# Tensor engine schedule of the layer-1 attention token pipeline: QKV, weighting and score products as separate stages

A Trainium2 kernel in raw Bass, reviewed for correctness before it was run.

## The reference

~~~python
import numpy as np
import jax
import jax.numpy as jnp
def _softmax(x, axis=-1):
    return jax.nn.softmax(x, axis=axis)
def _gelu(x):
    return jax.nn.gelu(x, approximate=True)
def _silu(x):
    return jax.nn.silu(x)
def _sigmoid(x):
    return jax.nn.sigmoid(x)
def _layernorm(x, axis=-1, eps=1e-05):
    m = jnp.mean(x, axis=axis, keepdims=True)
    v = jnp.var(x, axis=axis, keepdims=True)
    return (x - m) / jnp.sqrt(v + eps)
def _scatter_add(tgt, idx, src, axis=0):
    return tgt.at[idx].add(src)
def _segment_sum(src, seg, n):
    return jax.ops.segment_sum(src, seg, n)
kernel_name = 'mk_adaln_d2_jaxref_r4_f7faf7'
def setup_inputs(seed: int=0):
    np.random.seed(seed)
    _w = jnp.asarray
    def _L0_attn_setup():
        import jax, jax.numpy as jnp
        import numpy as np
        B, T, C = (4, 1024, 256)
        H = 16
        D = C // H
        EPS = 1e-06
        def _phi(x):
            return jax.nn.elu(x) + 1.0
        key = jax.random.key(seed)
        k1, k2, k3 = jax.random.split(key, 3)
        x = jax.random.normal(k1, (B, T, C), dtype=jnp.float32)
        Wqkv = jax.random.normal(k2, (3 * C, C), dtype=jnp.float32) * (1.0 / np.sqrt(C))
        Wproj = jax.random.normal(k3, (C, C), dtype=jnp.float32) * (1.0 / np.sqrt(C))
        bproj = jnp.zeros((C,), dtype=jnp.float32)
        return {'x': x, 'Wqkv': Wqkv, 'Wproj': Wproj, 'bproj': bproj}
    _L0_attn_in = _L0_attn_setup()
    def _L0_ffn_setup():
        import jax, jax.numpy as jnp
        import numpy as np
        E, D, F = (8, 256, 1024)
        B, S = (4, 512)
        def _layernorm(x, g, b, eps=1e-05):
            mu = jnp.mean(x, axis=-1, keepdims=True)
            var = jnp.var(x, axis=-1, keepdims=True)
            return (x - mu) * jax.lax.rsqrt(var + eps) * g + b
        key = jax.random.key(seed)
        ks = jax.random.split(key, 5)
        return {'input_features': jax.random.normal(ks[0], (B, S, D), jnp.float32), 'centroids': jax.random.normal(ks[1], (E, D), jnp.float32) * 0.1, 'ln_g': jnp.ones((E, D), jnp.float32), 'ln_b': jnp.zeros((E, D), jnp.float32), 'w1': jax.random.normal(ks[2], (E, F, D), jnp.float32) * (1.0 / np.sqrt(D).astype(np.float32)), 'b1': jnp.zeros((E, F), jnp.float32), 'w2': jax.random.normal(ks[3], (E, D, F), jnp.float32) * (1.0 / np.sqrt(F).astype(np.float32)), 'b2': jnp.zeros((E, D), jnp.float32)}
    _L0_ffn_in = _L0_ffn_setup()
    _L0_c = _w((lambda *s: np.random.randn(*s).astype(np.float32) * 0.05)(8, 256))
    _L0_wmod = _w((lambda *s: np.random.randn(*s).astype(np.float32) * 0.05)(256, 6 * 256) * 256 ** (-0.5))
    def _L1_attn_setup():
        import jax, jax.numpy as jnp
        import numpy as np
        import math
        B, S, DM, H = (4, 1024, 256, 16)
        HD = DM // H
        key = jax.random.key(seed)
        ks = jax.random.split(key, 5)
        def xavier(k, shape):
            bound = math.sqrt(6.0 / (shape[0] + shape[1]))
            return jax.random.uniform(k, shape, jnp.float32, -bound, bound)
        return {'x': jax.random.normal(ks[0], (B, S, DM), jnp.float32), 'Wq': xavier(ks[1], (DM, DM)), 'Wk': xavier(ks[2], (DM, DM)), 'Wv': xavier(ks[3], (DM, DM)), 'Wfc': xavier(ks[4], (DM, DM))}
    _L1_attn_in = _L1_attn_setup()
    def _L1_ffn_setup():
        import jax, jax.numpy as jnp
        import numpy as np
        key = jax.random.key(seed)
        k0, k1, k2, k3 = jax.random.split(key, 4)
        B, S, D, F, E = (8, 512, 256, 512, 8)
        x = jax.random.normal(k0, (B, S, D), dtype=jnp.float32)
        Wg = jax.random.normal(k1, (D, E), dtype=jnp.float32) * 0.02
        W1 = jax.random.normal(k2, (E, D, F), dtype=jnp.float32) * 0.02
        W2 = jax.random.normal(k3, (E, F, D), dtype=jnp.float32) * 0.02
        return {'x': x, 'Wg': Wg, 'W1': W1, 'W2': W2}
    _L1_ffn_in = _L1_ffn_setup()
    _L1_c = _w((lambda *s: np.random.randn(*s).astype(np.float32) * 0.05)(8, 256))
    _L1_wmod = _w((lambda *s: np.random.randn(*s).astype(np.float32) * 0.05)(256, 6 * 256) * 256 ** (-0.5))
    _d = {'L0_attn_x': _L0_attn_in['x'], 'L0_attn_Wqkv': _L0_attn_in['Wqkv'], 'L0_attn_Wproj': _L0_attn_in['Wproj'], 'L0_attn_bproj': _L0_attn_in['bproj'], 'L0_ffn_centroids': _L0_ffn_in['centroids'], 'L0_ffn_ln_g': _L0_ffn_in['ln_g'], 'L0_ffn_ln_b': _L0_ffn_in['ln_b'], 'L0_ffn_w1': _L0_ffn_in['w1'], 'L0_ffn_b1': _L0_ffn_in['b1'], 'L0_ffn_w2': _L0_ffn_in['w2'], 'L0_ffn_b2': _L0_ffn_in['b2'], 'L0_c': _L0_c, 'L0_wmod': _L0_wmod, 'L1_attn_Wq': _L1_attn_in['Wq'], 'L1_attn_Wk': _L1_attn_in['Wk'], 'L1_attn_Wv': _L1_attn_in['Wv'], 'L1_attn_Wfc': _L1_attn_in['Wfc'], 'L1_ffn_Wg': _L1_ffn_in['Wg'], 'L1_ffn_W1': _L1_ffn_in['W1'], 'L1_ffn_W2': _L1_ffn_in['W2'], 'L1_c': _L1_c, 'L1_wmod': _L1_wmod}
    _x0 = _d['L0_attn_x']
    _d['L0_attn_x'] = jax.random.normal(jax.random.fold_in(jax.random.key(seed), 1), (8, 512, 256), dtype=_x0.dtype)
    del _x0
    return _d
def reference(L0_attn_x, L0_attn_Wqkv, L0_attn_Wproj, L0_attn_bproj, L0_ffn_centroids, L0_ffn_ln_g, L0_ffn_ln_b, L0_ffn_w1, L0_ffn_b1, L0_ffn_w2, L0_ffn_b2, L0_c, L0_wmod, L1_attn_Wq, L1_attn_Wk, L1_attn_Wv, L1_attn_Wfc, L1_ffn_Wg, L1_ffn_W1, L1_ffn_W2, L1_c, L1_wmod):
    def _L0_attn_ref(x, Wqkv, Wproj, bproj):
        import jax, jax.numpy as jnp
        import numpy as np
        B, T, C = (4, 1024, 256)
        H = 16
        D = C // H
        EPS = 1e-06
        def _phi(x):
            return jax.nn.elu(x) + 1.0
        b, t, c = x.shape
        qkv = jnp.einsum('btc,ec->bte', x, Wqkv)
        qkv = qkv.reshape(b, t, 3, H, D)
        q, k, v = (qkv[:, :, 0], qkv[:, :, 1], qkv[:, :, 2])
        q = _phi(q)
        k = _phi(k)
        kv = jnp.einsum('bnhd,bnhm->bhdm', k, v)
        k_sum = k.sum(axis=1)
        out = jnp.einsum('bnhd,bhdm->bnhm', q, kv)
        normalizer = jnp.einsum('bnhd,bhd->bnh', q, k_sum) + EPS
        out = out / normalizer[..., None]
        out = out.reshape(b, t, c)
        out = jnp.einsum('btc,oc->bto', out, Wproj) + bproj
        return out
    def _L0_ffn_ref(input_features, centroids, ln_g, ln_b, w1, b1, w2, b2):
        import jax, jax.numpy as jnp
        import numpy as np
        E, D, F = (8, 256, 1024)
        B, S = (4, 512)
        def _layernorm(x, g, b, eps=1e-05):
            mu = jnp.mean(x, axis=-1, keepdims=True)
            var = jnp.var(x, axis=-1, keepdims=True)
            return (x - mu) * jax.lax.rsqrt(var + eps) * g + b
        Bf, Sf, Df = input_features.shape
        x = input_features.reshape(-1, Df)
        aff = x @ centroids.T
        assign = jnp.argmax(aff, axis=1)
        order = jnp.argsort(assign)
        xs = x[order]
        es = assign[order]
        alpha = jax.nn.sigmoid(jnp.take_along_axis(aff[order], es[:, None], axis=1))
        nE = centroids.shape[0]
        y = jnp.zeros_like(xs)
        for e in range(nE):
            h = _layernorm(xs, ln_g[e], ln_b[e])
            h = jax.nn.relu(h @ w1[e].T + b1[e])
            ye = xs + h @ w2[e].T + b2[e]
            y = y + jnp.where((es == e)[:, None], ye, 0.0)
        out_sorted = alpha * y + (1.0 - alpha) * xs
        inv = jnp.argsort(order)
        return out_sorted[inv].reshape(Bf, Sf, Df)
    def _L1_attn_ref(x, Wq, Wk, Wv, Wfc):
        import jax, jax.numpy as jnp
        import numpy as np
        import math
        B, S, DM, H = (4, 1024, 256, 16)
        HD = DM // H
        b, s, dm = x.shape
        h, hd = (H, dm // H)
        Q = (x @ Wq.T).reshape(b, s, h, hd)
        K = (x @ Wk.T).reshape(b, s, h, hd)
        V = (x @ Wv.T).reshape(b, s, h, hd)
        scores = jnp.einsum('bshd,bstd->bsht', Q, K) / math.sqrt(hd)
        attn = jax.nn.softmax(scores, axis=-1)
        out = jnp.einsum('bsht,bstd->bshd', attn, V).reshape(b, s, dm)
        return out @ Wfc.T
    def _L1_ffn_ref(x, Wg, W1, W2):
        import jax, jax.numpy as jnp
        import numpy as np
        B, S, D = x.shape
        E = Wg.shape[1]
        T = B * S
        cap = max(1, T // E)
        xt = x.reshape(T, D)
        logits = xt @ Wg
        probs = jax.nn.softmax(logits, axis=-1)
        pT = probs.T
        _, top_idx = jax.lax.top_k(pT, cap)
        sel = jnp.zeros((E, T), dtype=bool).at[jnp.arange(E)[:, None], top_idx].set(True)
        masked = jnp.where(sel, pT, -jnp.inf)
        assigned = sel.any(axis=0)
        tok2exp = jnp.where(assigned, jnp.argmax(masked, axis=0), jnp.argmax(pT, axis=0))
        weights = jnp.take_along_axis(probs, tok2exp[:, None], axis=1)[:, 0]
        out = jnp.zeros_like(xt)
        for e in range(E):
            gate = jnp.where(tok2exp == e, weights, 0.0)
            h = jax.nn.gelu(xt @ W1[e], approximate=False) @ W2[e]
            out = out + gate[:, None] * h
        return out.reshape(B, S, D)
    x = L0_attn_x
    mod = (_silu(L0_c) @ L0_wmod).reshape(L0_c.shape[0], 6, 1, -1)
    sa, ca, ga, sb, cb, gb = (mod[:, 0], mod[:, 1], mod[:, 2], mod[:, 3], mod[:, 4], mod[:, 5])
    ga = (2 * (ga >= 0) - 1) * jnp.maximum(jnp.abs(ga), 0.25)
    gb = (2 * (gb >= 0) - 1) * jnp.maximum(jnp.abs(gb), 0.25)
    h = _layernorm(x, axis=-1) * (1 + ca) + sa
    x = x + ga * _L0_attn_ref(h, L0_attn_Wqkv, L0_attn_Wproj, L0_attn_bproj)
    h = _layernorm(x, axis=-1) * (1 + cb) + sb
    x = x + gb * _L0_ffn_ref(h, L0_ffn_centroids, L0_ffn_ln_g, L0_ffn_ln_b, L0_ffn_w1, L0_ffn_b1, L0_ffn_w2, L0_ffn_b2)
    mod = (_silu(L1_c) @ L1_wmod).reshape(L1_c.shape[0], 6, 1, -1)
    sa, ca, ga, sb, cb, gb = (mod[:, 0], mod[:, 1], mod[:, 2], mod[:, 3], mod[:, 4], mod[:, 5])
    ga = (2 * (ga >= 0) - 1) * jnp.maximum(jnp.abs(ga), 0.25)
    gb = (2 * (gb >= 0) - 1) * jnp.maximum(jnp.abs(gb), 0.25)
    h = _layernorm(x, axis=-1) * (1 + ca) + sa
    x = x + ga * _L1_attn_ref(h, L1_attn_Wq, L1_attn_Wk, L1_attn_Wv, L1_attn_Wfc)
    h = _layernorm(x, axis=-1) * (1 + cb) + sb
    x = x + gb * _L1_ffn_ref(h, L1_ffn_Wg, L1_ffn_W1, L1_ffn_W2)
    return x
_drawn_inputs = setup_inputs
def setup_inputs(seed=0):
    import zlib
    import numpy as np
    out = dict(_drawn_inputs(seed))
    spreads = {'L0_attn_bproj': (0.0, 0.1),
     'L0_ffn_ln_g': (1.0, 0.2),
     'L0_ffn_ln_b': (0.0, 0.536),
     'L0_ffn_b1': (0.0, 0.53),
     'L0_ffn_b2': (0.0, 0.372)}
    factors = {'L1_ffn_Wg': 8.0, 'L1_ffn_W1': 8.0, 'L1_ffn_W2': 8.0}
    for name, (base, spread) in spreads.items():
        noise = np.random.default_rng([zlib.crc32(name.encode()), seed]).standard_normal(out[name].shape)
        drawn = base * np.exp(spread * noise) if base else spread * noise
        out[name] = jnp.asarray(drawn.astype(out[name].dtype))
    for name, factor in factors.items():
        out[name] = (out[name] * factor).astype(out[name].dtype)
    return out
~~~

## The kernel before

This version passed the check below.

Parts that the change does not touch are left out, as marked.

~~~python
from contextlib import ExitStack
import numpy as np
import concourse.bass as bass
from concourse import mybir
ALU = mybir.AluOpType
ACT = mybir.ActivationFunctionType
AX = mybir.AxisListType
F32 = mybir.dt.float32
I32 = mybir.dt.int32
U32 = mybir.dt.uint32
P = 128
B, S, D = 8, 512, 256
T = B * S
NT = T // P
TB = S // P
C = D // P
H, HD = 16, 16
E = 8
F0, F1 = 1024, 512
NTILE = NT + E - 1
CAP = T // E
LN_EPS = 1e-5
ATT_EPS = 1e-6
PROB_BITS = 30
SA, CA, GA, SB_, CB, GB = range(6)
def constants():
# ... lines 27 to 29 left out
    ones = np.ones((P, P))
    blocks = (p[:, None] // HD == p[None, :] // HD)
    iota_e = np.tile(np.arange(E) - E, (P, 1))
    restart = np.tile((np.arange(E * NT) % NT != 0), (P, 1))
    tile_no = np.tile(np.arange(NTILE + 1), (P, 1))
# ... lines 35 to 38 left out
N_CONST = 4 * P + E + E * NT + NTILE + 1
def two_layer_kernel(nc, a, dbg=None):
    ctx = ExitStack()
    with ctx:
        def sbuf(name, cols, dt=F32):
            return ctx.enter_context(nc.sbuf_tensor(name, [P, cols], dt))
        def sem(name):
            return ctx.enter_context(nc.semaphore(name))
# ... lines 47 to 63 left out
        psall = ctx.enter_context(nc.psum_tensor("psall", [P, 8 * 512], F32))
# ... lines 65 to 84 left out
        mod_d = nc.dram_tensor("mod_rows", [B, 2 * 6 * D], F32).ap()
        slots_in = nc.dram_tensor("slots_in", [NTILE * P, D], F32).ap()
        slots_out = nc.dram_tensor("slots_out", [NTILE * P, D], F32).ap()
# ... lines 88 to 106 left out
        def settle(eng):
            eng.nop(nofuse=True)
        def bc_mid(ap, n):
            return ap.unsqueeze(1).broadcast_to([ap.shape[0], n, ap.shape[1]])
# ... lines 111 to 122 left out
        with nc.Block() as block:
# ... lines 124 to 141 left out
            def _(eng):
# ... lines 143 to 154 left out
                ch.sync()
                for part in (CA, CB):
                    ch.put(eng.tensor_scalar(mr3[0:B, :, part, :], mr3[0:B, :, part, :], 1.0, None, ALU.add))
                    ch.put(eng.tensor_scalar(modT4[:, :, 2 * part:2 * part + 2, :],
                                             modT4[:, :, 2 * part:2 * part + 2, :], 1.0, None, ALU.add))
                ga3, gs3 = (g[0:B, :].rearrange("p (l d) -> p l d", l=2) for g in (g_abs, g_sgn))
                for part in (GA, GB):
                    g = mr3[0:B, :, part, :]
                    ch.put(eng.tensor_scalar(gs3, g, 0.0, 2.0, ALU.is_ge, ALU.mult))
                    ch.do(eng.scalar_tensor_tensor(ga3, g, -1.0, g, ALU.mult, ALU.max))
# ... lines 165 to 203 left out
        bproj = cv(D)
        hT = cv(C * S).rearrange("p (c n) -> p c n", c=C)
        nb = cv(TB * D)
        nb3 = nb.rearrange("p (k d) -> p k d", d=D)
# ... lines 208 to 219 left out
        def load_modbc(eng, parts):
            for n, (l, j) in enumerate(parts):
                eng.dma_start(modbc[:, :, n, :],
                              mod_rows4[:, l, j, :].unsqueeze(0).broadcast_to([P, B, D])).then_inc(s_modbc, 16)
        names = ("mv std n nT hT q kv eq ek phiq phik kvo kvm att oT pr xa mv2 std2 h hTT hT2 aff affc gp mv3 std3 n2")
        ev = {n: sem("a_" + n) for n in names.split()}
        with nc.Block() as block:
# ... lines 227 to 304 left out
            def _(eng):
                with eng.Fori(0, B) as b:
                    def mT(part, c):
                        return modT4[:, 0, 2 * part + c, bass.ds(b, 1)]
                    eng.wait_ge(ev["mv"], b + 1)
                    stddev(eng).then_inc(ev["std"], 1)
                    eng.wait_ge(ev["nT"], b + 1)
                    settle(eng)
                    for c in range(C):
                        last = eng.activation(hT[:, c, :], ps[c][:, :], ACT.Identity, scale=mT(CA, c), bias=mT(SA, c))
                    last.then_inc(ev["hT"], 1)
                    eng.wait_ge(ev["q"], b + 1)
                    for c in range(C):
# ... lines 318 to 328 left out
                    for c in range(C):
                        last = eng.activation(hT[:, c, :], ps[c][:, :], ACT.Copy)
                    last.then_inc(ev["hT2"], 1)
            @block.tensor
            def _(eng):
                eng.wait_ge(s_cst, 16)
                eng.wait_ge(s_wa, 64)
                with eng.Fori(0, B) as b:
# ... lines 337 to 340 left out
                    last.then_inc(ev["nT"], 1)
                    eng.wait_ge(ev["hT"], b + 1)
                    for j in range(C):
                        for c in range(C):
                            last = eng.matmul(ps[2 + j][:, :], wqkv[:, c, j * P:(j + 1) * P], hT[:, c, :], start=c == 0, stop=c == C - 1)
                    last.then_inc(ev["q"], 1)
                    for k in range(TB):
                        for c in range(C):
                            last = eng.matmul(ps[4 + k][:, :], hT[:, c, k * P:(k + 1) * P], wqkv[:, c, D:3 * D], start=c == 0, stop=c == C - 1)
                        last.then_inc(ev["kv"], 1)
                    eng.wait_ge(ev["phiq"], b + 1)
# ... lines 352 to 357 left out
                    for c in range(C):
                        eng.matmul(ps[c][:, :], kvm[c], fq3[:, c, :], start=True, stop=True)
                        last = eng.matmul(ps[4 + c][:, :], ksm[c], fq3[:, c, :], start=True, stop=True)
                    last.then_inc(ev["att"], 1)
                    eng.wait_ge(ev["oT"], b + 1)
# ... lines 363 to 373 left out
                    for k in range(TB):
                        for c in range(C):
                            last = eng.matmul(ps[2][:, k * E:(k + 1) * E], hT[:, c, k * P:(k + 1) * P], cent[:, c, :], start=c == 0, stop=c == C - 1)
                    last.then_inc(ev["aff"], 1)
        cv = Carve(whi)
# ... lines 379 to 382 left out
        bit, thr, cand, add_i = (cv(E, I32) for _ in range(4))
        part, ngt = cv(E), cv(E)
        texp_f = cv(NTILE + 1)
        cmp = cv((NTILE + 1) * E)
# ... lines 387 to 390 left out
        def prefix_pe(eng, src):
            eng.matmul(ps[0][:, 0:NT * E], before, src, start=True, stop=True)
            return eng.matmul(ps[1][:, 0:NT * E], ones, src, start=True, stop=True)
        def prefix_dve(eng, ch):
            ch.do(eng.tensor_copy(tt.rearrange("p (e t) -> p e t", e=E), ps[1][:, 0:NT * E].rearrange("p (t e) -> p e t", e=E)))
# ... lines 396 to 450 left out
        class Tile:
# ... lines 452 to 454 left out
            def after(self, n):
                return not self.static or self.j >= n
        def pipeline(eng, stages, head, count=NTILE):
            def step(i, at):
                for lag, stage in stages:
                    if not isinstance(i, int) or 0 <= at - lag < count:
                        stage(Tile(i, at - lag))
            for at in range(head):
                step(0, at)
            pairs = (count - head) // 2
            with eng.Fori(0, pairs) as i:
                for k in range(2):
                    step(i, head + k)
            for at in range(head + 2 * pairs, count + max(lag for lag, _ in stages)):
                step(0, at)
        def expert_stage(tag, cv, w_up, w_down, nf, prep_in, hidden_act, finish, waits):
# ... lines 471 to 607 left out
        GR = P // 8
        cv = Carve(whi)
        modbc = cv(B * 4 * D).rearrange("p (b j d) -> p b j d", b=B, d=D)
        wqkv1 = cv(C * 3 * D).rearrange("p (c n) -> p c n", c=C)
        wfc = cv(C * D).rearrange("p (c n) -> p c n", c=C)
        wg = cv(C * E).rearrange("p (c e) -> p c e", c=C)
        mask = cv(32)
        ebd = [cv(GR * P).rearrange("p (g n) -> p g n", g=GR) for _ in range(2)]
        hTk, oTk, n1 = cv(D), cv(D), cv(D)
        qkT = cv(4 * P)
        cw = Carve(wlo)
        qk16 = [cw(4 * 8 * P).rearrange("p (n t) -> p n t", n=4 * 8) for _ in range(2)]
        qg = [cw(H * P).rearrange("p (t h) -> p t h", t=P) for _ in range(2)]
        h1s, h1T, tmp1, tmp2 = cw(D), cw(D), cw(D), cw(D)
        vp = [cw(GR * (HD + 1)).rearrange("p (g n) -> p g n", g=GR) for _ in range(2)]
        sc = [cw(GR * 32).rearrange("p (g n) -> p g n", n=32) for _ in range(2)]
        fin = [vs[:, 0:D], vs[:, D:2 * D]]
        vrow, orow = vs[:, 2 * D:3 * D], vs[:, 3 * D:4 * D]
        oc = extra[:, 0:D].rearrange("p (g d) -> p g d", g=GR)
        ln1, ln2 = ([(small[:, o:o + 6], small[:, o + 6:o + 8], small[:, o + 8:o + 9]) for o in at] for at in ((0, 9), (18, 27)))
        mx1, rs1 = small[:, 64:80], small[:, 80:96]
        b_s = psall[:, 0:4 * 512].rearrange("p (g n) -> p g n", g=GR)
        b_qk, b_turn, b_o, b_v = ps[4], ps[5], ps[6], ps[7]
        b_pv = b_o[:, 0:GR * (HD + 1)].rearrange("p (g n) -> p g n", g=GR)
        b_lg = b_o[:, 480:480 + E]
        b_pr = b_v[:, D:2 * D]
        qk_d = [nc.dram_tensor(f"qk_turn{i}", [4 * P, P], F32).ap() for i in range(2)]
        v_d = nc.dram_tensor("v_turn", [NT, P, D], F32).ap()
        o_d = [nc.dram_tensor(f"o_turn{i}", [P, D], F32).ap() for i in range(2)]
        class Token:
# ... lines 638 to 640 left out
            def after(self, n):
                return not self.static or self.t >= n
            def wait(self, eng, s, ahead):
                if self.after(-ahead):
                    count = self.t + (ahead + 1)
                    eng.wait_ge(s, min(count, NT) if self.static else count)
        def token_pipeline(eng, stages):
            head = 12
            def step(i, at):
# ... lines 650 to 659 left out
            for at in range(NT, NT + max(max(lags) for lags, _ in stages)):
                step(0, at)
        names = "f mv1 rs1 n nT hT qkv qke qo ss comp msk sub ex et pv oc tO oT pr pa mv2 rs2 h h1r tH h1T lg key gi"
        c_ = {n: sem("c_" + n) for n in names.split()}
        s_gat = [sem(f"s_gat{i}") for i in range(2)]
        s_qst, s_qld, s_vld, s_ost, s_old = (sem(n) for n in ("s_qst", "s_qld", "s_vld", "s_ost", "s_old"))
        s_vone, s_ebz = sem("s_vone"), sem("s_ebz")
        with nc.Block() as block:
            @block.sync
            def _(eng):
                eng.dma_start(wqkv1, a["wqkv1"]).then_inc(s_wa, 16)
                eng.dma_start(wfc, a["wfc"]).then_inc(s_wa, 16)
                eng.dma_start(wg, a["wg"]).then_inc(s_wa, 16)
# ... lines 673 to 679 left out
                def load_qk(t):
                    eng.wait_ge(s_qst, t.t * 32 + 32)
                    settle(eng)
                    t.wait(eng, c_["ss"], -2)
                    eng.dma_start(qk16[t.par][0:HD], qk_d[t.par].rearrange("(n d) t -> d n t", d=HD)).then_inc(s_qld, 16)
                def load_v(t):
                    if t.after(2):
                        eng.wait_ge(c_["pv"], t.t - 1)
                    else:
                        eng.wait_ge(s_vone, 1)
                    settle(eng)
                    eng.dma_start(vp[t.par][:, :, 0:HD], v_d[bass.ds(t.t, 1)].rearrange("o (g t) (h d) -> (o t h) g d", g=GR, d=HD)
                                  ).then_inc(s_vld, 16)
                def store_o(t):
                    eng.wait_ge(c_["oc"], t.t + 1)
                    eng.dma_start(o_d[t.par].rearrange("(g t) (h d) -> (t h) g d", g=GR, d=HD), oc).then_inc(s_ost, 16)
                def load_o(t):
                    eng.wait_ge(s_ost, t.t * 16 + 16)
                    if t.after(1):
                        eng.wait_ge(c_["tO"], t.t)
                    eng.dma_start(orow, o_d[t.par]).then_inc(s_old, 16)
                token_pipeline(eng, [(8, store_o), (8, load_o), (6, load_v), (2, store_qkv), (2, load_qk)])
            @block.gpsimd
            def _(eng):
                eng.memset(vp[0][:, :, HD:HD + 1], 1.0)
                eng.memset(vp[1][:, :, HD:HD + 1], 1.0).then_inc(s_vone, 1)
                eng.memset(ebd[0], 0.0)
                eng.memset(ebd[1], 0.0).then_inc(s_ebz, 1)
                eng.wait_ge(s_wa, 128)
                def gather(t):
# ... lines 710 to 716 left out
                def mask_scores(t):
                    eng.wait_ge(c_["comp"], t.t + 1)
                    s3 = sc[t.par]
                    eng.tensor_tensor(s3, s3, bc_mid(mask, GR), ALU.add).then_inc(c_["msk"], 1)
                token_pipeline(eng, [(5, mask_scores), (0, gather)])
            @block.vector
            def _(eng):
# ... lines 724 to 731 left out
                def mb(t, j):
                    return modbc[:, bass.ds(t.b, 1), j, :].rearrange("p o d -> p (o d)")
                def moments(t, ln, names, done):
                    settle(eng)
                    then(t, names, eng.bn_stats(ln[0], xt(t)))
                    settle(eng)
                    eng.bn_aggr(ln[1], ln[0]).then_inc(c_[done], 1)
                def add_experts(t):
                    eng.wait_ge(s_gat[t.par], t.pairs * 16 + 16)
                    then(t, "t1", eng.scalar_tensor_tensor(tmp1, fin[t.par], weight[:, bass.ds(t.t, 1)], mb(t, 0), ALU.mult, ALU.mult))
                    eng.tensor_tensor(xt(t), xt(t), tmp1, ALU.add).then_inc(c_["f"], 1)
                    eng.wait_ge(c_["f"], t.t + 1)
                    moments(t, ln1[t.par], "b1", "mv1")
                def add_attention(t):
                    eng.wait_ge(c_["pr"], t.t + 1)
                    eng.tensor_tensor(tmp2, b_pr, mb(t, 1), ALU.mult).then_inc(c_["pa"], 1)
                    eng.wait_ge(c_["pa"], t.t + 1)
                    then(t, "x2", eng.tensor_tensor(xt(t), xt(t), tmp2, ALU.add))
                    moments(t, ln2[t.par], "b2", "mv2")
                def norm1(t):
                    eng.wait_ge(c_["rs1"], t.t + 1)
                    if t.after(1):
                        eng.wait_ge(c_["nT"], t.t)
                    eng.tensor_scalar(n1, xt(t), ln1[t.par][1][:, 0:1], ln1[t.par][2], ALU.subtract, ALU.mult).then_inc(c_["n"], 1)
                def norm2(t):
                    eng.wait_ge(c_["rs2"], t.t + 1)
                    if t.after(1):
                        eng.wait_ge(c_["h1r"], t.t)
                        eng.wait_ge(c_["tH"], t.t)
                    then(t, "n2a", eng.tensor_scalar(h1s, xt(t), ln2[t.par][1][:, 0:1], ln2[t.par][2], ALU.subtract, ALU.mult))
                    then(t, "n2b", eng.tensor_tensor(h1s, h1s, mb(t, 2), ALU.mult))
                    eng.tensor_tensor(h1s, h1s, mb(t, 3), ALU.add).then_inc(c_["h"], 1)
                def keep_logits(t):
                    eng.wait_ge(c_["lg"], t.t + 1)
                    settle(eng)
                    eng.tensor_copy(key3[:, bass.ds(t.t, 1), :].rearrange("p o e -> p (o e)"), b_lg).then_inc(c_["key"], 1)
                def sub_max(t):
                    s3 = sc[t.par]
                    eng.wait_ge(c_["msk"], t.t + 1)
                    then(t, "mx", eng.tensor_reduce(mx1, s3, AX.X, ALU.max))
                    eng.tensor_tensor(s3, s3, bc_last(mx1, 32), ALU.subtract).then_inc(c_["sub"], 1)
                def turn_exp(t):
                    eng.wait_ge(c_["ex"], t.t + 1)
                    if t.after(2):
                        eng.wait_ge(c_["pv"], t.t - 1)
                    else:
                        eng.wait_ge(s_ebz, 1)
                    for q in range(4):
                        rows_q = slice(32 * q, 32 * q + 32)
                        last = eng.transpose(ebd[t.par][rows_q, :, 32 * q:32 * q + 32], sc[t.par][rows_q])
                    last.then_inc(c_["et"], 1)
                def divide(t):
                    eng.wait_ge(c_["pv"], t.t + 1)
                    if t.after(1):
                        eng.wait_ge(s_ost, t.t * 16)
                    then(t, "rc", eng.reciprocal(rs1, b_pv[:, :, HD]))
                    eng.tensor_tensor(oc, b_pv[:, :, 0:HD], bc_last(rs1, HD), ALU.mult).then_inc(c_["oc"], 1)
                token_pipeline(eng, [(2, norm1), (11, norm2), (8, divide), (10, add_attention), (6, turn_exp), (5, sub_max),
                                     (1, add_experts), (11, keep_logits)])
            @block.scalar
            def _(eng):
                s_l = [sem("ca_l1"), sem("ca_l2")]
                eng.preload_act_table_set("natural_log_exp_and_others")
                def rstd_of(t, n, ln, mv_name, done):
                    eng.wait_ge(c_[mv_name], t.t + 1)
                    eng.activation(ln[2], ln[1][:, 1:2], ACT.Ln, bias=eps_t[:, :]).then_inc(s_l[n], 1)
                    eng.wait_ge(s_l[n], t.t + 1)
                    eng.activation(ln[2], ln[2], ACT.Exp, scale=-0.5).then_inc(c_[done], 1)
                def rstd1(t):
                    rstd_of(t, 0, ln1[t.par], "mv1", "rs1")
                def rstd2(t):
                    rstd_of(t, 1, ln2[t.par], "mv2", "rs2")
                def shift_h(t):
                    eng.wait_ge(c_["nT"], t.t + 1)
                    if t.after(1):
                        eng.wait_ge(c_["qkv"], t.t)
                    settle(eng)
                    for c in range(C):
                        last = eng.activation(hTk[:, c * P:(c + 1) * P], b_turn[:, c * P:(c + 1) * P], ACT.Identity,
                                              scale=modT4[:, 1, 2 * CA + c, bass.ds(t.b, 1)], bias=modT4[:, 1, 2 * SA + c, bass.ds(t.b, 1)])
                    last.then_inc(c_["hT"], 1)
                def copy_oT(t):
                    eng.wait_ge(c_["tO"], t.t + 1)
                    if t.after(1):
                        eng.wait_ge(c_["pr"], t.t)
                    eng.activation(oTk, b_turn[:, D:2 * D], ACT.Copy).then_inc(c_["oT"], 1)
                def compact(t):
                    eng.wait_ge(c_["ss"], t.t + 1)
                    t.wait(eng, c_["et"], -2)
                    for q in range(4):
                        rows_q = slice(32 * q, 32 * q + 32)
                        last = eng.activation(sc[t.par][rows_q], b_s[rows_q, :, 32 * q:32 * q + 32], ACT.Copy)
                    last.then_inc(c_["comp"], 1)
                def order_q(t):
                    eng.wait_ge(s_qld, t.t * 16 + 16)
                    t.wait(eng, c_["ss"], -2)
                    eng.activation(qg[t.par][0:HD], qk16[t.par][0:HD, 0:H, :].rearrange("p h t -> p t h"), ACT.Copy).then_inc(c_["qo"], 1)
                def keep_qkv(t):
                    eng.wait_ge(c_["qkv"], t.t + 1)
                    if t.after(1):
                        eng.wait_ge(s_qst, t.t * 32)
                    eng.activation(qkT, b_qk[:, :], ACT.Copy)
                    eng.activation(vrow, b_v[:, 0:D], ACT.Copy).then_inc(c_["qke"], 1)
                def keep_h(t):
                    eng.wait_ge(c_["h"], t.t + 1)
                    settle(eng)
                    eng.activation(rows3[:, bass.ds(t.t, 1), :].rearrange("p o d -> p (o d)"), h1s, ACT.Copy).then_inc(c_["h1r"], 1)
                    eng.wait_ge(c_["tH"], t.t + 1)
                    if t.after(1):
                        eng.wait_ge(c_["lg"], t.t)
                    eng.activation(h1T, b_turn[:, 0:D], ACT.Copy).then_inc(c_["h1T"], 1)
                def exps(t):
                    eng.wait_ge(c_["sub"], t.t + 1)
                    eng.activation(sc[t.par], sc[t.par], ACT.Exp, scale=HD ** -0.5).then_inc(c_["ex"], 1)
                token_pipeline(eng, [(2, shift_h), (5, compact), (11, keep_h), (2, keep_qkv), (9, copy_oT), (3, order_q),
                                     (1, rstd1), (10, rstd2), (5, exps)])
            @block.tensor
            def _(eng):
                eng.wait_ge(s_wa, 128)
                def scores(t):
                    eng.wait_ge(c_["qo"], t.t + 1)
                    t.wait(eng, c_["comp"], -1)
                    return lambda g: eng.matmul(b_s[:, g, :], qg[t.par][0:HD, 8 * g:8 * g + 8, :].rearrange("p t h -> p (t h)"),
                                                qk16[t.par][0:HD, H:2 * H, 8 * g:8 * g + 8].rearrange("p h t -> p t h"),
                                                start=True, stop=True)
                def weigh(t):
                    eng.wait_ge(c_["et"], t.t + 1)
                    eng.wait_ge(s_vld, t.t * 16 + 16)
                    t.wait(eng, c_["oc"], -1)
                    t.wait(eng, c_["key"], -4)
                    return lambda g: eng.matmul(b_pv[:, g, :], ebd[t.par][:, g, :], vp[t.par][:, g, :], start=True, stop=True)
                def products(tq, ts, tw):
                    works = [(start(t), done, count) for start, t, done, count in
                             ((qkv, tq, "qkv", 5 * C), (weigh, tw, "pv", GR), (scores, ts, "ss", GR)) if t]
                    for g in range(GR):
                        for work, done, count in works:
                            for n in range(g * count // GR, (g + 1) * count // GR):
                                last = work(n)
                                if n == count - 1:
                                    last.then_inc(c_[done], 1)
                def turn_n(t):
                    eng.wait_ge(c_["n"], t.t + 1)
                    t.wait(eng, c_["oT"], -8)
                    for c in range(C):
                        last = eng.transpose(b_turn[:, c * P:(c + 1) * P], n1[:, c * P:(c + 1) * P], ident)
                    last.then_inc(c_["nT"], 1)
                def turn_o(t):
                    eng.wait_ge(s_old, t.t * 16 + 16)
                    t.wait(eng, c_["h1T"], -2)
                    t.wait(eng, c_["hT"], 7)
                    for c in range(C):
                        last = eng.transpose(b_turn[:, D + c * P:D + (c + 1) * P], orow[:, c * P:(c + 1) * P], ident)
                    last.then_inc(c_["tO"], 1)
                def qkv(t):
                    eng.wait_ge(c_["hT"], t.t + 1)
                    if t.after(1):
                        eng.wait_ge(c_["qke"], t.t)
                    t.wait(eng, c_["pa"], -8)
                    def part(g):
                        m, c = g // C, g % C
                        if m < 4:
                            return eng.matmul(b_qk[:, m * P:(m + 1) * P], wqkv1[:, c, m * P:(m + 1) * P],
                                              hTk[:, c * P:(c + 1) * P], start=c == 0, stop=c == C - 1)
                        return eng.matmul(b_v[:, 0:D], hTk[:, c * P:(c + 1) * P], wqkv1[:, c, 2 * D:3 * D],
                                          start=c == 0, stop=c == C - 1)
                    return part
                def turn_h(t):
                    eng.wait_ge(c_["h"], t.t + 1)
                    t.wait(eng, c_["hT"], 9)
                    t.wait(eng, c_["oT"], 1)
                    t.wait(eng, c_["h1T"], -1)
                    for c in range(C):
                        last = eng.transpose(b_turn[:, c * P:(c + 1) * P], h1s[:, c * P:(c + 1) * P], ident)
                    last.then_inc(c_["tH"], 1)
                def project(t):
                    eng.wait_ge(c_["oT"], t.t + 1)
                    t.wait(eng, c_["pa"], -1)
                    t.wait(eng, c_["qke"], 7)
                    for c in range(C):
                        last = eng.matmul(b_pr, oTk[:, c * P:(c + 1) * P], wfc[:, c, :], start=c == 0, stop=c == C - 1)
                    last.then_inc(c_["pr"], 1)
                def logits(t):
                    eng.wait_ge(c_["h1T"], t.t + 1)
                    t.wait(eng, c_["key"], -1)
                    t.wait(eng, c_["oc"], 3)
                    for c in range(C):
                        last = eng.matmul(b_lg, h1T[:, c * P:(c + 1) * P], wg[:, c, :], start=c == 0, stop=c == C - 1)
                    last.then_inc(c_["lg"], 1)
                token_pipeline(eng, [(2, turn_n), (10, project), (11, turn_h), (9, turn_o), (11, logits), ((2, 4, 7), products)])
        q_sub, q_exp, q_part, q_cnt, q_gt, q_ng, q_eq, q_pe, q_one, q_pre, q_plan = (
            sem("q_" + n) for n in "sub exp part cnt gt ng eq pe one pre plan".split())
        thr_f, cand_f = thr.bitcast(F32), cand.bitcast(F32)
        with nc.Block() as block:
            @block.sync
            def _(eng):
                eng.dma_start(wlo[:, 0:8192], a["W1"]).then_inc(s_l1w, 16)
                eng.dma_start(wlo[:, 8192:16384], a["W2"]).then_inc(s_l1w, 16)
            @block.vector
            def _(eng):
                ch = Chain(eng, "s_vq")
                ch.do(eng.tensor_reduce(mx, key3, AX.X, ALU.max))
                eng.tensor_tensor(key3, key3, bc_last(mx, E), ALU.subtract).then_inc(q_sub, 1)
                eng.wait_ge(q_exp, 1)
                ch.do(eng.tensor_reduce(mx, key3, AX.X, ALU.add))
                ch.do(eng.reciprocal(mx, mx))
                ch.do(eng.tensor_tensor(key3, key3, bc_last(mx, E), ALU.mult))
                ch.put(eng.memset(thr, 0))
                ch.put(eng.memset(bit, 1 << (PROB_BITS - 1)))
                ch.sync()
                with eng.Fori(0, PROB_BITS) as i:
                    ch.loop(i, 5)
                    ch.do(eng.tensor_tensor(cand, thr, bit, ALU.bitwise_or))
                    ch.do(eng.tensor_tensor(te(tmp), key3, bc_mid(cand_f, NT), ALU.is_ge))
                    eng.tensor_reduce(part, te(tmp).rearrange("p t e -> p e t"), AX.X, ALU.add).then_inc(q_part, 1)
                    eng.wait_ge(q_cnt, i + 1)
                    ch.do(eng.scalar_tensor_tensor(add_i, ps[0][:, 0:E], float(CAP), bit, ALU.is_ge, ALU.mult))
                    ch.put(eng.tensor_tensor(thr, thr, add_i, ALU.bitwise_or))
                    ch.put(eng.tensor_scalar(bit, bit, 1, None, ALU.logical_shift_right))
                    ch.sync()
                    ch.end(PROB_BITS)
                ch.do(eng.tensor_tensor(te(gtx), key3, bc_mid(thr_f, NT), ALU.is_gt))
                eng.tensor_reduce(part, te(gtx).rearrange("p t e -> p e t"), AX.X, ALU.add).then_inc(q_gt, 1)
                eng.tensor_tensor(te(sel), key3, bc_mid(thr_f, NT), ALU.is_equal).then_inc(q_eq, 1)
                eng.wait_ge(q_pe, 1)
                ch.do(eng.tensor_scalar(ngt, ps[2][:, 0:E], -1.0, float(CAP), ALU.mult, ALU.add))
                prefix_dve(eng, ch)
                ch.do(eng.tensor_tensor(te(rank), te(rank), bc_mid(ngt, NT), ALU.is_lt))
                eng.wait_ge(q_eq, 1)
                ch.do(eng.tensor_tensor(sel, sel, rank, ALU.mult))
                ch.do(eng.tensor_tensor(sel, sel, gtx, ALU.add))
                ch.do(eng.tensor_reduce(anyt, te(sel), AX.X, ALU.max))
                ch.do(eng.tensor_tensor(tmp, key[:, :], sel, ALU.mult))
                ch.do(eng.scalar_tensor_tensor(tmp, sel, -1.0, tmp, ALU.add, ALU.add))
                ch.do(eng.tensor_tensor(te(tmp), te(tmp), bc_last(anyt, E), ALU.mult))
                ch.do(eng.tensor_scalar(anyt, anyt, -1.0, 1.0, ALU.mult, ALU.add))
                ch.do(eng.tensor_tensor(key3, key3, bc_last(anyt, E), ALU.mult))
                ch.do(eng.tensor_tensor(key[:, :], key[:, :], tmp, ALU.add))
                choose(eng, ch).then_inc(q_one, 1)
                ch.put(eng.tensor_copy(weight[:, :], mx))
                eng.wait_ge(q_pre, 1)
                place(eng, ch)
                eng.memset(small[:, 0:1], 0.0).then_inc(q_plan, 1)
            @block.scalar
            def _(eng):
                eng.wait_ge(q_sub, 1)
                eng.activation(key[:, :], key[:, :], ACT.Exp).then_inc(q_exp, 1)
            @block.tensor
            def _(eng):
                with eng.Fori(0, PROB_BITS) as i:
                    eng.wait_ge(q_part, i + 1)
                    eng.matmul(ps[0][:, 0:E], ones, part, start=True, stop=True).then_inc(q_cnt, 1)
                eng.wait_ge(q_gt, 1)
                eng.matmul(ps[2][:, 0:E], ones, part, start=True, stop=True)
                eng.wait_ge(q_eq, 1)
                prefix_pe(eng, sel).then_inc(q_pe, 1)
                eng.wait_ge(q_one, 1)
                prefix_pe(eng, onehot).then_inc(q_pre, 1)
            @block.gpsimd
            def _(eng):
                eng.wait_ge(q_plan, 1)
                scatter_rows(eng, NT)
        def waits1(eng, who):
            if who == "tensor":
                eng.wait_ge(s_l1w, 32)
        def prep1(eng, e, dst, bank):
            return eng.activation(dst, bank[:, 0:D], ACT.Copy)
        def gelu1(eng, e, dst, banks):
            return eng.activation(dst, banks[0][:, :], ACT.Gelu)
        def finish1(eng, e, dst, bank):
            return eng.tensor_copy(dst, bank[:, 0:D])
        expert_stage("f1", Carve(rows), wlo[:, 0:8192].rearrange("p (e c n) -> p e c n", e=E, c=C),
                     wlo[:, 8192:16384].rearrange("p (e f n) -> p e f n", e=E, n=D), F1 // P, prep1, gelu1, finish1, waits1)
        cv = Carve(whi)
        gb1 = cv(B * D).rearrange("p (b d) -> p b d", b=B)
        fr = [cv(D) for _ in range(TB)]
        z_gb, z_gi, z_f, z_out = (sem("z_" + n) for n in "gb gi f out".split())
        z_gat = [sem(f"z_gat{k}") for k in range(TB)]
        with nc.Block() as block:
            @block.sync
            def _(eng):
                eng.dma_start(gb1, mod_rows4[:, 1, GB, :].unsqueeze(0).broadcast_to([P, B, D])).then_inc(z_gb, 16)
                out_b = a["out"].rearrange("(b k p) d -> b p k d", k=TB, p=P)
                with eng.Fori(0, B) as b:
                    eng.wait_ge(z_f, b * TB + (TB + 1))
                    eng.dma_start(out_b[bass.ds(b, 1)].rearrange("o p k d -> p (o k) d"), x3[:, bass.ds(b * TB, TB), :]).then_inc(z_out, 16)
                eng.wait_ge(z_out, 16 * B)
            @block.gpsimd
            def _(eng):
                with eng.Fori(0, B) as b:
                    for k in range(TB):
                        eng.wait_ge(z_f, b * TB + 1)
                        eng.tensor_copy(idx[k % 2][:, :], slot_i[:, bass.ds(b * TB + k, 1)]).then_inc(z_gi, 1)
                        eng.wait_ge(z_gi, b * TB + (k + 1))
                        settle(eng)
                        eng.indirect_dma_start(fr[k], None, slots_out, bass.IndirectOffsetOnAxis(idx[k % 2][:, :].bitcast(U32), 0),
                                               bounds_check=NTILE * P - 1, oob_is_err=False).then_inc(z_gat[k], 16)
                        if k >= 1:
                            eng.wait_ge(z_gat[k - 1], b * 16 + 16)
            @block.vector
            def _(eng):
                ch = Chain(eng, "s_vz")
                eng.memset(small[:, 0:1], 0.0).then_inc(z_f, 1)
                eng.wait_ge(z_gb, 16)
                with eng.Fori(0, B) as b:
# ... lines 1036 to 1043 left out
def kernel(L0_attn_x, L0_attn_Wqkv, L0_attn_Wproj, L0_attn_bproj, L0_ffn_centroids, L0_ffn_ln_g, L0_ffn_ln_b,
# ... lines 1045 to 1054 left out
    arrays = {
# ... lines 1056 to 1067 left out
        "wmod": np.stack([k_major(L0_wmod), k_major(L1_wmod)], 1),
        "wqkv1": np.concatenate([k_major(turned(w)) for w in (L1_attn_Wq, L1_attn_Wk, L1_attn_Wv)], 2),
        "wfc": k_major(turned(L1_attn_Wfc)),
        "wg": k_major(L1_ffn_Wg),
# ... lines 1072 to 1078 left out
    for name, arr in arrays.items():
        arr = np.ascontiguousarray(arr)
        feed["in_" + name] = arr
        aps[name] = nc.dram_tensor("in_" + name, arr.shape, mybir.dt.from_np(arr.dtype), kind="ExternalInput").ap()
    aps["out"] = nc.dram_tensor("out", [T, D], F32, kind="ExternalOutput").ap()
# ... lines 1084 to 1087 left out
~~~

## The change

The tensor engine's share of the layer-1 token pipeline is written as one plain stage per product. `qkv`, `weigh` and `scores` each do their own waits, issue their matmuls back to back and raise their semaphore on the last one, replacing the combined `products` stage that interleaved the three. `qkv` now stands before `turn_o`, so its wait on `hT` also protects the turning bank for `turn_o`, and the separate `hT` wait there is dropped. The matmuls, lags, banks and semaphores stay the same.

~~~diff
--- before.py
+++ after.py
@@ -850,26 +850,21 @@
                 eng.wait_ge(s_wa, 128)
                 def scores(t):
                     eng.wait_ge(c_["qo"], t.t + 1)
                     t.wait(eng, c_["comp"], -1)
-                    return lambda g: eng.matmul(b_s[:, g, :], qg[t.par][0:HD, 8 * g:8 * g + 8, :].rearrange("p t h -> p (t h)"),
-                                                qk16[t.par][0:HD, H:2 * H, 8 * g:8 * g + 8].rearrange("p h t -> p t h"),
-                                                start=True, stop=True)
+                    for g in range(GR):
+                        last = eng.matmul(b_s[:, g, :], qg[t.par][0:HD, 8 * g:8 * g + 8, :].rearrange("p t h -> p (t h)"),
+                                          qk16[t.par][0:HD, H:2 * H, 8 * g:8 * g + 8].rearrange("p h t -> p t h"),
+                                          start=True, stop=True)
+                    last.then_inc(c_["ss"], 1)
                 def weigh(t):
                     eng.wait_ge(c_["et"], t.t + 1)
                     eng.wait_ge(s_vld, t.t * 16 + 16)
                     t.wait(eng, c_["oc"], -1)
                     t.wait(eng, c_["key"], -4)
-                    return lambda g: eng.matmul(b_pv[:, g, :], ebd[t.par][:, g, :], vp[t.par][:, g, :], start=True, stop=True)
-                def products(tq, ts, tw):
-                    works = [(start(t), done, count) for start, t, done, count in
-                             ((qkv, tq, "qkv", 5 * C), (weigh, tw, "pv", GR), (scores, ts, "ss", GR)) if t]
                     for g in range(GR):
-                        for work, done, count in works:
-                            for n in range(g * count // GR, (g + 1) * count // GR):
-                                last = work(n)
-                                if n == count - 1:
-                                    last.then_inc(c_[done], 1)
+                        last = eng.matmul(b_pv[:, g, :], ebd[t.par][:, g, :], vp[t.par][:, g, :], start=True, stop=True)
+                    last.then_inc(c_["pv"], 1)
                 def turn_n(t):
                     eng.wait_ge(c_["n"], t.t + 1)
                     t.wait(eng, c_["oT"], -8)
                     for c in range(C):
@@ -877,25 +872,22 @@
                     last.then_inc(c_["nT"], 1)
                 def turn_o(t):
                     eng.wait_ge(s_old, t.t * 16 + 16)
                     t.wait(eng, c_["h1T"], -2)
-                    t.wait(eng, c_["hT"], 7)
                     for c in range(C):
                         last = eng.transpose(b_turn[:, D + c * P:D + (c + 1) * P], orow[:, c * P:(c + 1) * P], ident)
                     last.then_inc(c_["tO"], 1)
                 def qkv(t):
                     eng.wait_ge(c_["hT"], t.t + 1)
                     if t.after(1):
                         eng.wait_ge(c_["qke"], t.t)
                     t.wait(eng, c_["pa"], -8)
-                    def part(g):
-                        m, c = g // C, g % C
-                        if m < 4:
-                            return eng.matmul(b_qk[:, m * P:(m + 1) * P], wqkv1[:, c, m * P:(m + 1) * P],
-                                              hTk[:, c * P:(c + 1) * P], start=c == 0, stop=c == C - 1)
-                        return eng.matmul(b_v[:, 0:D], hTk[:, c * P:(c + 1) * P], wqkv1[:, c, 2 * D:3 * D],
-                                          start=c == 0, stop=c == C - 1)
-                    return part
+                    for m in range(4):
+                        for c in range(C):
+                            eng.matmul(b_qk[:, m * P:(m + 1) * P], wqkv1[:, c, m * P:(m + 1) * P], hTk[:, c * P:(c + 1) * P], start=c == 0, stop=c == C - 1)
+                    for c in range(C):
+                        last = eng.matmul(b_v[:, 0:D], hTk[:, c * P:(c + 1) * P], wqkv1[:, c, 2 * D:3 * D], start=c == 0, stop=c == C - 1)
+                    last.then_inc(c_["qkv"], 1)
                 def turn_h(t):
                     eng.wait_ge(c_["h"], t.t + 1)
                     t.wait(eng, c_["hT"], 9)
                     t.wait(eng, c_["oT"], 1)
@@ -916,9 +908,9 @@
                     t.wait(eng, c_["oc"], 3)
                     for c in range(C):
                         last = eng.matmul(b_lg, h1T[:, c * P:(c + 1) * P], wg[:, c, :], start=c == 0, stop=c == C - 1)
                     last.then_inc(c_["lg"], 1)
-                token_pipeline(eng, [(2, turn_n), (10, project), (11, turn_h), (9, turn_o), (11, logits), ((2, 4, 7), products)])
+                token_pipeline(eng, [(2, turn_n), (10, project), (11, turn_h), (2, qkv), (9, turn_o), (11, logits), (7, weigh), (4, scores)])
         q_sub, q_exp, q_part, q_cnt, q_gt, q_ng, q_eq, q_pe, q_one, q_pre, q_plan = (
             sem("q_" + n) for n in "sub exp part cnt gt ng eq pe one pre plan".split())
         thr_f, cand_f = thr.bitcast(F32), cand.bitcast(F32)
         with nc.Block() as block:
~~~

## The check

The check is the build for the chip, then a run in the instruction-level simulator with its race detector on. The run must end, and the outputs must be finite and agree with the reference within bounds. The ways it can end:

A. it passes
B. a data race: two accesses to the same memory (SBUF, PSUM or DRAM) that nothing orders, a PSUM bank conflict among them
C. a semaphore race: a wait that different increments can meet, or an increment or clear that is not ordered with a wait and can change what the wait sees
D. deadlock or hang: instructions wait on each other for ever, whether the build finds the cycle, the simulator stops, or the run times out
E. NaN or inf turns up in an output or on the way
F. wrong values: finite, but they differ from the reference by more than the check allows
G. a read of memory that was never written or still holds another tile's data, or an access out of bounds
H. the build refuses the kernel: no space, an operand or instruction that the hardware rules do not allow, or a check of the builder such as low-precision accumulation
I. the chip stops the program with an error

## The review, before the run

Notation: at step `at`, a stage of lag L handles token at-L. NT = 32, the head is 12 steps, the drain runs to step 42. New tensor order: turn_n(at-2), project(at-10), turn_h(at-11), qkv(at-2), turn_o(at-9), logits(at-11), weigh(at-7), scores(at-4).

**Bank 5 (`b_turn`), the removed wait: least trust.**
- `turn_o` writes columns D:2D of the bank whose columns 0:D `shift_h` reads on ScalarE. The Trainium skill's PSUM page counts a write and a read in one bank and quadrant as a collision even at disjoint columns.
- The old `t.wait(eng, c_["hT"], 7)` asked for (at-9)+8 = at-1. `qkv`, now earlier in the same step, has `eng.wait_ge(c_["hT"], t.t + 1)`, which is (at-2)+1 = at-1: the same count.
- Head, steps 9 and 10: `turn_h` does not run yet, but `qkv` does.
- Drain, from step 34: `qkv` is gone, but step 33 already waited for hT >= 32, the old wait's cap.
- `keep_h`'s read: `turn_o` still waits for `h1T` of token at-11. Next step's `turn_n` follows `logits`, which waited for that `h1T`, and itself waits for `oT` of token at-9. In the drain, `turn_h`'s wait on `oT` covers it.

**Bank 7 (`b_v`, `b_pr`).**
- `project` waits for `qke` through token at-3 before it writes.
- `qkv` waits for `pa` at (at-2)-7 = at-9, so token at-10's VectorE read is over.
- `keep_qkv` can now run while later tensor stages run, but none of turn_o, logits, weigh or scores touches bank 4 or 7.

**Bank 6 (`b_pv`, `b_lg`).** `logits` waits for `oc` through token at-8 and `key` through at-12. `weigh` waits for `oc` through at-8 and `key` through at-11. Their relative order is unchanged.

**Banks 0–3 and 4.** `scores` waits for `comp` of token at-5. `qkv` waits for `qke` of token at-3. Both are explicit.

**Orderings lost with the interleave.**
- `qkv` used to be raised at g = 15, after the waits of `weigh` and `scores`. Its consumers are `keep_qkv` and the next `shift_h`. They guard `qkT`/`vrow` by `s_qst` and `hTk` by `qkv` itself.
- `pv` no longer implies the waits of `scores`. `divide`, `turn_exp` and `load_v` need only the `weigh` matmuls, and `divide` has `s_ost` for `oc`.
- `o_d` reuse: `load_o` of token t-1 waits for `tO` of t-2 before `store_o` of t in the same queue.
- `qk16` and `qg` reuse waits for `ss`, still raised on the last `scores` matmul.

**Deadlock.** Moving `qkv` ahead makes turn_o and logits follow `pa`(at-10), `qke`(at-3) and `hT`(at-2).
- `pa`(at-10) needs `project`(at-10), earlier in the step. VectorE reaches it after norm1, norm2 and divide, whose tensor inputs come from earlier steps.
- `hT`(at-2) needs `turn_n`, earlier in the step.
- On ScalarE, `keep_h` needs `turn_h`, before `qkv`; `keep_qkv` needs `qkv`; `copy_oT` needs `turn_o`, after `qkv`. The two orders agree.
- `weigh` needs `keep_logits`(at-11), after `logits`. `scores` needs `compact`(at-5), which needs the previous step's `ss`.
- No cycle found.

**Counts.** One increment per token each for qkv (10 matmuls), pv (16) and ss (16), as before: 32 in all.

**Accumulation.** Each `b_qk` group has both c terms in sequence before the next `start`, and so has `b_v`. `b_pr` and `b_lg` groups are closed before another matmul starts in their bank. No partial sum loses its written bits.

**Shapes, operands, numerics.** Operands, slices and start/stop flags are copied unchanged. Results do not depend on the issue order. No new memory is read.

**Build.** Other engines already pass plain integer lags to `token_pipeline`, so the single-lag form is supported. No name from `products` or `part` remains. The runs of consecutive waits are shorter than before.

Chances: A 92%, B 3%, C 1%, D 2%, E 0.3%, F 0.5%, G 0.4%, H 0.6%, I 0.2%.
Forecast: A.

## The result

The version passed the check.

## Which parts matter

Each of these was run through the same check:

- the change without its part at lines 854 to 856 (from `return lambda g: eng.matmul(b_s[:, g, :], qg[t.par][0:HD, 8 * g:8 * g `) of the kernel before: deadlocked ("DeadlockException: Deadlock detected! / simulate(): machine quiescent with 15 timeline(s) still parked — deadlock: /   core 0 I-3244: parked on SemWait { wait: SyncWait { sync_type: semaphore, id: 174, ant_name: Some("c_ss"), wait_mode: sem_ge_imm, wait_value: Some(1), wait_reg: None }, receive_overhead_ns: 0 }")
- the change without its part at lines 862 to 871 (from `return lambda g: eng.matmul(b_pv[:, g, :], ebd[t.par][:, g, :], vp[t.p`) of the kernel before: deadlocked ("DeadlockException: Deadlock detected! / simulate(): machine quiescent with 12 timeline(s) still parked — deadlock: /   core 0 I-3276: parked on SemWait { wait: SyncWait { sync_type: semaphore, id: 181, ant_name: Some("c_oc"), wait_mode: sem_ge_imm, wait_value: Some(1), wait_reg: None }, receive_overhead_ns: 0 }")
- the change without its part at lines 890 to 897 (from `def part(g):`) of the kernel before: deadlocked ("DeadlockException: Deadlock detected! / simulate(): machine quiescent with 14 timeline(s) still parked — deadlock: /   core 0 I-3224: parked on SemWait { wait: SyncWait { sync_type: semaphore, id: 172, ant_name: Some("c_qke"), wait_mode: sem_ge_imm, wait_value: Some(1), wait_reg: None }, receive_overhead_ns: 0 }")

## Why

The rewrite keeps every matmul and every increment, and each ordering it gives up is either replaced by a wait that still stands or was not needed.

**Bank 5, the dropped wait in `turn_o`.** `turn_o` writes columns D:2D of `b_turn`, while `shift_h` on ScalarE reads columns 0:D of the same bank.
- The old line `t.wait(eng, c_["hT"], 7)` asked for at-1 at pipeline step `at`, since `turn_o` has lag 9: (at-9)+8.
- `qkv` has lag 2 and waits with `eng.wait_ge(c_["hT"], t.t + 1)`, which is (at-2)+1, the same count. It stands before `(9, turn_o)` in the new list.
- `turn_h`, earlier still, has `t.wait(eng, c_["hT"], 9)`: (at-11)+10, again at-1. So from step 11 to the end of the drain the dropped wait was already covered.
- Steps 9 and 10 remain. There `turn_o` runs and `turn_h` does not, and only the place of `qkv` in the list protects the bank.

The slip would be to drop the wait but list `(2, qkv)` after `(9, turn_o)`. At step 9 the other waits of `turn_o` lead back to token 0's `oc`, not to `shift_h` of token 7. The transposes could then write the bank while ScalarE reads it. This was not run.

**Bank 7, `qkv` moved ahead.** `project` writes `b_pr` after `t.wait(eng, c_["qke"], 7)`. `qkv` then writes `b_v` in the same bank after `t.wait(eng, c_["pa"], -8)`, which is (at-2)-7 = at-9. Token at-10, which `project` has just written, has therefore been read by `add_attention`.

The move makes `turn_o` and `logits` wait behind that read. No cycle follows: `project` precedes `qkv` in the step, and VectorE's earlier stages need tensor results only from earlier steps.

**The increments.** `products` called the functions that the stages returned, and raised `c_[done]` on the last call. Each stage must now issue its own matmuls and raise its own semaphore. The three runs with a part left out show this. In each, one stage still returns a callable while `products` is no longer listed, so its matmuls are never issued.
- `scores` left as it was: `c_ss` is never raised. The printed wait is `c_ss` for 1. In the printed code that value fits `compact` of token 0 at step 5, or `load_qk` of token 2 at step 4, both after `scores` of token 0 at step 4 should have raised it or alongside it.
- `weigh` left as it was: `divide` of token 0 at step 8 waits for a `pv` that step 7 never raised, so `oc` stays at 0. The printed wait on `c_oc` for 1 fits `store_o` of token 0 or `weigh` of token 1, both at step 8.
- `qkv` left as it was: `keep_qkv` of token 0 at step 2 waits for `qkv`, so `qke` stays at 0. `qkv` of token 1 at step 3 has a wait on `c_qke` for 1, but the tensor engine stops before it, in `turn_n` of token 1, at the wait on `n` for 2: `norm1` of token 1 needs `rstd1` of token 1, which ScalarE, held in `keep_qkv` of token 0, never reaches. So the printed wait probably belongs to a stage in the lines left out, such as `store_qkv`.

**Orderings that only the interleave gave.** The combined stage took the waits of all three products before any matmul. Now `pv` no longer implies the waits of `scores`. `divide` and `turn_exp` need only the `weigh` matmuls, and `divide` guards `oc` with `s_ost`. `scores` keeps its wait on `comp`.

**Not settled.** No run restored the old order of `turn_o` and `qkv`, or kept the dropped wait. The pass shows that the whole is ordered in the simulator. That `qkv`'s place carries steps 9 and 10 is read from the code.

## On a chip

A simulator pass does not show whether the separate stages are faster or slower on a chip than the interleaved ones; nothing shown measures it. The single increment on the last matmul of each stage rests on the Trainium skill's page on TensorE and its clock gate, which reports that matmuls finish in program order.

## The review in hindsight

The forecast was right. The deciding step was working out the dropped wait as a number: "The old `t.wait(eng, c_["hT"], 7)` asked for (at-9)+8 = at-1", set against the same count in `qkv`, with steps 9 and 10 and the drain looked at separately.

One simplification was missed. The review justified the drain by step 33's wait in `qkv`, but `turn_h` asks for at-1, capped at 32 as the old wait was, in every step from 11 on, drain included. That leaves steps 9 and 10 as the only ones resting on the new place of `qkv`, which narrows the doubtful place further than the review said.

The counts line, "One increment per token each for qkv (10 matmuls), pv (16) and ss (16)", touched what the runs with a part left out later turned into deadlocks: each stage must now raise its own semaphore.

## What to carry to other kernels

When a wait is deleted because another stage is said to cover it, write both counts in terms of the pipeline step, check that the covering wait stands earlier in the same engine's order, then check the head and drain steps where only one of the two stages runs. When a combined stage is split, check that each piece issues its own work and raises its own semaphore: in the three runs here where one piece still returned a callable, the kernel deadlocked. In these runs the message named a wait on that semaphore or on one further down the chain, not the stage that failed to raise it.
